# A change to a kernel

A Trainium2 kernel in raw Bass. Each change is traced through the code before it is run; then its result is given, and at the end why.

## The inputs

From the reference program:

~~~python
kernel_name = 'mk_gnn_preln_d2_gnn_r64_96c50f'
~~~

The reference program's inputs, by name, type and shape:

~~~text
x: float32 [50000, 128]
src: int32 [12500]
dst: int32 [12500]
edge_attr_128: float32 [12500, 128]
edge_weight1: float32 [12500, 1]
L0_gnn_W_in: float32 [128, 128]
L0_gnn_b_in: float32 [128]
L0_gnn_Wq: float32 [2, 128, 128]
L0_gnn_bq: float32 [2, 128]
L0_gnn_Wk: float32 [2, 128, 128]
L0_gnn_bk: float32 [2, 128]
L0_gnn_Wv: float32 [2, 128, 128]
L0_gnn_bv: float32 [2, 128]
L0_gnn_We: float32 [2, 1, 128]
L0_gnn_Wskip: float32 [2, 128, 128]
L0_gnn_bskip: float32 [2, 128]
L0_gnn_Wbeta: float32 [2, 384, 1]
L0_gnn_bn_gamma: float32 [2, 128]
L0_gnn_bn_beta: float32 [2, 128]
L1_gnn_u: float32 [64, 128]
L1_gnn_W1a: float32 [256, 256]
L1_gnn_b1a: float32 [256]
L1_gnn_W1b: float32 [256, 128]
L1_gnn_b1b: float32 [128]
L1_gnn_W2a: float32 [384, 256]
L1_gnn_b2a: float32 [256]
L1_gnn_W2b: float32 [256, 128]
L1_gnn_b2b: float32 [128]
~~~

## The kernel

This version passes the check below. Parts that the changes do not touch are left out, as marked.

~~~python
from collections import namedtuple
from contextlib import ExitStack, contextmanager
import concourse.bass as bass
from concourse import mybir
ALU = mybir.AluOpType
ACT = mybir.ActivationFunctionType
F32 = mybir.dt.float32
I32 = mybir.dt.int32
NODES, EDGES, D, HEADS, LAYERS = 50000, 12500, 128, 4, 2
HD = D // HEADS
TILE, TILES = 125, 4
CH = TILE * TILES
NCHUNK, ECHUNK = NODES // CH, EDGES // CH
# ... lines 14 to 16 left out
MAPW = 16
NOWHERE = 1 << 20
AHEAD = 16
def Group(**named):
    return namedtuple("Group", named)(**named)
def made(k):
    return k + AHEAD + 1
def pipeline(eng, n, unroll, stages, peel=0):
# ... lines 25 to 27 left out
        for lag, stage in stages:
# ... lines 29 to 40 left out
def phase(nc, name):
    sems, begin = [], []
    def sem(n, at=0):
        sems.append(nc.alloc_semaphore(f"{name}_{n}"))
# ... lines 45 to 47 left out
    def start(eng):
        for s, at in begin:
            eng.sem_inc(s, at)
# ... lines 51 to 62 left out
def hold(sp, seen, sem, value):
    sp.wait_ge(sem, value)
    sp.sem_inc(seen, 1)
def rows_of(table, row0):
    return table[bass.ds(row0, CH), :].rearrange("(p j) f -> p (j f)", j=TILES)
def cols_of(table, col0, n=CH):
    return table[:, bass.ds(col0, n)]
# ... lines 70 to 75 left out
def move_rows(eng, out, in_, sem, n=16):
    eng.dma_start(out[0:SPLIT], in_[0:SPLIT]).then_inc(sem, n)
    eng.dma_start(out[SPLIT:TILE], in_[SPLIT:TILE]).then_inc(sem, n)
def flat(buf, q):
    return buf[:, q].rearrange("p j f -> p (j f)")
def tile_cols(t, j, ordered):
    return t[:, j:CH:TILES] if ordered else t[:, j * TILE:(j + 1) * TILE]
def by_tile(ps):
    return ps[:, 0:CH].rearrange("f (j p) -> f j p", j=TILES)
def in_order(t, ordered):
    return t.rearrange("f (p j) -> f j p", j=TILES) if ordered else t.rearrange("f (j p) -> f j p", j=TILES)
def prepare(nc, a, w, scratch):
    with phase(nc, "prep") as ph, nc.Block() as block:
        loaded, ones_made, pool_made = ph.count("loaded"), ph.count("ones_made"), ph.count("pool_made")
# ... lines 90 to 106 left out
        ps = ph.ps("small")
# ... lines 108 to 111 left out
            def load(dst, src):
                sp.dma_start(dst, src).then_inc(loaded, 16)
                n_loads.append(1)
# ... lines 115 to 174 left out
        def _(dve):
# ... lines 176 to 201 left out
            dve.sem_inc(dve_made, 99 - n)
        @block.tensor
        def _(pe):
            pe.wait_ge(loaded, all_loaded)
# ... lines 206 to 208 left out
            last.then_inc(pe_made, 1)
# ... lines 210 to 213 left out
            for h in range(2):
                last = pe.matmul(psg[:, 300 + h:301 + h], w2u[:, h * 128:(h + 1) * 128], ucol[:], start=True, stop=True)
            last.then_inc(pe_made, 1)
def norm_stats(dve, x, st, stats_made):
    for j in range(x.shape[1]):
        last = dve.bn_stats(st[:, j], x[:, j])
    last.then_inc(stats_made, 1)
def norm_aggr(dve, st, mv, stats_seen, aggr_made):
    dve.sem_inc(stats_seen, 1)
    for j in range(st.shape[1]):
        last = dve.bn_aggr(mv[:, j], st[:, j])
    last.then_inc(aggr_made, 1)
def norm_bias(dve, nb, mv, rstd, sem):
    dve.scalar_tensor_tensor(out=nb, in0=mv[:, :, 0], scalar=-1.0, in1=rstd, op0=ALU.mult, op1=ALU.mult).then_inc(sem, 1)
def norm_relu(act, xn, x, rstd, nb, sem):
    for j in range(x.shape[1]):
        last = act.activation(xn[:, j], x[:, j], ACT.Relu, bias=nb[:, j:j + 1], scale=rstd[:, j:j + 1])
    last.then_inc(sem, 1)
def to_T(pe, ps, rows, ident, sem):
    for j in range(TILES):
        last = pe.transpose(ps[:, j * TILE:(j + 1) * TILE], rows[:, j], ident[0:TILE, 0:TILE])
    last.then_inc(sem, 1)
def to_rows(pe, ps, t, ident, ordered, sem):
# ... lines 237 to 339 stand in the diff
                    pe.wait_ge(m.xn, made(k))
                    pe.wait_ge(m.h0, made(k - 2))
                    to_T(pe, psT[q % 2], xn[:, q % 2], w.ident, m.xT)
                def first(k, q, r):
                    pe.wait_ge(m.h0, made(k))
                    pe.wait_ge(m.h1, made(k - 2))
# ... lines 346 to 370 stand in the diff
        agg = ph.sb("agg", [128, 3, 2])
        sq = ph.sb("sq", [128, 3])
        tmp = ph.sb("tmp", [128, 8])
        rs = ph.sb("rs", [128, 4])
        ratio = EDGES / NODES
        @block.vector
        def _(dve):
            n = 0
# ... lines 379 to 383 left out
            after(dve.bn_aggr(agg[:, 0], w.ystats[:]))
            after(dve.bn_aggr(agg[:, 1], w.wends[:]))
            after(dve.bn_aggr(agg[:, 2], w.ends[:]))
            after(dve.tensor_tensor(sq[:], agg[:, :, 0], agg[:, :, 0], ALU.mult))
            after(dve.tensor_tensor(sq[:], sq[:], agg[:, :, 1], ALU.add))
            after(dve.tensor_tensor(tmp[:, 0:1], agg[:, 1, 0:1], agg[:, 2, 0:1], ALU.subtract))
            after(dve.scalar_tensor_tensor(out=tmp[:, 1:2], in0=tmp[:, 0:1], scalar=ratio, in1=agg[:, 0, 0:1], op0=ALU.mult, op1=ALU.add))
# ... lines 391 to 396 left out
            after(dve.tensor_tensor(w.bn[:, 0:1], w.gamma[:, l:l + 1], rs[:, 1:2], ALU.mult))
            after(dve.tensor_tensor(tmp[:, 6:7], tmp[:, 1:2], w.bn[:, 0:1], ALU.mult))
            after(dve.tensor_tensor(w.bn[:, 1:2], w.beta[:, l:l + 1], tmp[:, 6:7], ALU.subtract))
        @block.gpsimd
        def _(pool):
            pool.wait_ge(done, 12)
            pool.tensor_tensor(rs[:, 1:2], rs[:, 0:1], w.power[:, 0:1], ALU.pow).then_inc(pool_done, 1)
def dense_second(nc, a, w, scratch):
    U = 8
    with phase(nc, "second") as ph:
        yin = ph.sb("yin", [128, U, CH])
        hin = ph.sb("hin", [128, U, CH])
        act1 = ph.sb("act1", [128, 2, CH])
        h2 = ph.sb("h2", [128, U, CH])
        rows = ph.sb("rows", [TILE, U, TILES, D])
        sig = ph.sb("sig", [128, 2, CH])
        y = ph.sb("y", [128, U, CH])
        psR = [ph.ps(f"psR{s}") for s in range(2)]
        psX = [ph.ps(f"psX{s}") for s in range(2)]
# ... lines 416 to 426 stand in the diff
                    hold(sp, ph.seen, m.h2, made(2 * t + 1 - U))
                    sp.dma_start(pair_cols(hin, q), cols_of(scratch.hT, t * 2 * CH, 2 * CH)).then_inc(h_loaded[q], 16)
                def store_rows(t, q, r):
                    hold(sp, ph.seen, m.rows, made(2 * t + 1))
                    dst = pair_rows(scratch.h2, t * 2 * CH)
                    sp.dma_start(dst[0:SPLIT], pair(rows, q)[0:SPLIT]).then_inc(rows_stored[q], 16)
                    sp.dma_start(dst[SPLIT:TILE], pair(rows, q)[SPLIT:TILE]).then_inc(rows_stored2[q], 16)
                def store_y(t, q, r):
# ... lines 435 to 440 stand in the diff
            @block.scalar
            def _(act):
                def bn(k, q, r):
                    act.wait_ge(y_loaded[q // 2], 16 * r + 16)
                    act.wait_ge(m.h2, made(k - 2))
                    act.activation(act1[:, q % 2], yin[:, q], ACT.Relu, bias=w.bn[:, 1:2], scale=w.bn[:, 0:1]).then_inc(m.bn, 1)
                def make_rows(k, q, r):
                    act.wait_ge(m.turned, made(k))
                    act.wait_ge(rows_stored[q // 2], 16 * r + 16)
                    act.wait_ge(rows_stored2[q // 2], 16 * r + 16)
                    act.copy(flat(rows, q), psR[q % 2][0:TILE]).then_inc(m.rows, 1)
                def make_sig(k, q, r):
                    act.wait_ge(m.xz, made(k))
# ... lines 454 to 461 stand in the diff
                    dve.wait_ge(m.xz, made(k - U))
                    dve.tensor_tensor(h2[:, q], act1[:, q % 2], hin[:, q], ALU.add).then_inc(m.h2, 1)
                def make_y(k, q, r):
                    dve.wait_ge(m.sig, made(k))
                    dve.wait_ge(m.ystats, made(k - U))
                    dve.wait_ge(y_stored[q // 2], 16 * r + 16)
                    dve.scalar_tensor_tensor(out=y[:, q], in0=psX[q % 2][:, 0:CH], scalar=w.bskip[:, 1:2],
                                             in1=sig[:, q % 2], op0=ALU.add, op1=ALU.mult).then_inc(m.y, 1)
# ... lines 470 to 476 stand in the diff
                    pe.wait_ge(m.rows, made(k - 2))
                    to_rows(pe, psR[q % 2], h2[:, q], w.ident, False, m.turned)
                def skip(k, q, r):
                    pe.wait_ge(m.h2, made(k))
                    pe.wait_ge(m.y, made(k - 2))
                    pe.matmul(psZ[q % 2][:, 0:CH], w.gate_h[:, 1], h2[:, q], start=True, stop=True)
                    pe.matmul(psX[q % 2][:, 0:CH], w.Wskip[:, 1], h2[:, q], start=True, stop=True).then_inc(m.xz, 1)
                pipeline(pe, NCHUNK, U, [(2, skip), (2, turn)])
def dense_last(nc, a, w, scratch, out):
    U = 8
    with phase(nc, "last") as ph:
# ... lines 488 to 493 left out
        xn = ph.sb("xn", [TILE, 2, TILES, D])
        st = ph.sb("st", [TILE, 4, TILES, 6])
        mv = ph.sb("mv", [TILE, 4, TILES, 2])
        ve = ph.sb("ve", [TILE, 4, TILES])
        rstd = ph.sb("rstd", [TILE, 4, TILES])
        nb = ph.sb("nb", [TILE, 4, TILES])
# ... lines 500 to 502 left out
        psR, psT = ([ph.ps(f"{n}{s}") for s in range(2)] for n in ("psR", "psT"))
        psH = [ph.ps(f"psH{h}") for h in range(2)]
        psO = [ph.ps(f"psO{s}") for s in range(2)]
        y_loaded, x_loaded = ph.loaded("y_loaded", 4), ph.loaded("x_loaded", 4)
# ... lines 507 to 510 left out
        with nc.Block() as block:
            @block.sync
            def _(sp):
                ph.start(sp)
                def load(t, q, r):
                    hold(sp, ph.seen, m.bn, made(2 * t + 1 - U))
                    sp.dma_start(pair_cols(yin, q), cols_of(scratch.yT, t * 2 * CH, 2 * CH)).then_inc(y_loaded[q], 16)
                    hold(sp, ph.seen, m.xh, made(2 * t + 1 - U))
                    move_rows(sp, pair(hin, q), pair_rows(scratch.h2, t * 2 * CH), x_loaded[q])
                    move_rows(sp, pair(xin, q), pair_rows(a["x"], t * 2 * CH), x_loaded[q])
# ... lines 521 to 540 left out
                def make_xn(k, q, r):
                    act.wait_ge(m.nb, made(k))
                    act.wait_ge(m.xT, made(k - 2))
                    norm_relu(act, xn[:, q % 2], x1[:, q], rstd[:, q % 4], nb[:, q % 4], m.xn)
# ... lines 545 to 579 left out
                def stats(k, q, r):
                    dve.wait_ge(m.x1, made(k))
                    dve.wait_ge(m.aggr, made(k - 4))
                    norm_stats(dve, x1[:, q], st[:, q % 4], m.stats)
                def aggr(k, q, r):
                    dve.wait_ge(m.stats, made(k))
                    dve.wait_ge(m.xn, made(k - 4))
                    norm_aggr(dve, st[:, q % 4], mv[:, q % 4], m.seen, m.aggr)
                def bias(k, q, r):
                    dve.wait_ge(m.rstd, made(k))
                    dve.wait_ge(m.xn, made(k - 4))
                    norm_bias(dve, nb[:, q % 4], mv[:, q % 4], rstd[:, q % 4], m.nb)
# ... lines 592 to 603 left out
            def _(pe):
                def turn(k, q, r):
                    pe.wait_ge(m.bn, made(k))
                    pe.wait_ge(m.x1, made(k - 2))
                    to_rows(pe, psR[q % 2], act1[:, q % 2], w.ident, False, m.turned)
                def turn_back(k, q, r):
                    pe.wait_ge(m.xn, made(k))
                    pe.wait_ge(m.g, made(k - 2))
                    to_T(pe, psT[q % 2], xn[:, q % 2], w.ident, m.xT)
                def hidden(k, q, r):
# ... lines 614 to 616 left out
                    for h in range(2):
                        last = pe.matmul(psH[h][:, 0:CH], w.W2a[:, 0, h * 128:(h + 1) * 128], g[:, q % 2], start=True, stop=True)
                    last.then_inc(m.hidden, 1)
                def output(k, q, r):
# ... lines 621 to 623 left out
                    for j in range(TILES):
                        for h in range(2):
                            last = pe.matmul(psO[q % 2][0:TILE, j * D:(j + 1) * D], tile_cols(hid[:, q % 4, h], j, False), w.W2b[:, h],
                                             start=(h == 0), stop=(h == 1))
                    last.then_inc(m.o_ps, 1)
                pipeline(pe, NCHUNK, U, [(1, turn), (8, hidden), (6, turn_back), (10, output)])
def by_edge(t):
    return t.rearrange("f (p j) -> f j p", j=TILES)
def edge_window(scratch, col0):
    return scratch.dst_pad[0:1, bass.ds(col0, CH + 2)].to_broadcast([128, CH + 2])
def index_slot(table, e0):
    return table[bass.ds(e0, CH)].rearrange("(p j) -> p j", j=TILES)
def gather(pool, seen, rows, table, index, sem):
    pool.sem_inc(seen, 1)
    for j in range(TILES):
        pool.indirect_dma_start(rows[:, j], None, table, bass.IndirectOffsetOnAxis(index[:, j:j + 1], 0),
                                bounds_check=table.shape[0] - 1, oob_is_err=False).then_inc(sem, 16)
def scatter_ends(pool, seen, table, rows, index, sem):
    pool.sem_inc(seen, 1)
# ... lines 643 to 793 stand in the diff
    with phase(nc, f"att{l}") as ph:
        hd, hs = ph.sb("hd", [128, U, CH]), ph.sb("hs", [128, U, CH])
        ew = ph.sb("ew", [1, U, CH])
        win = ph.sb("win", [128, U, CH + 2], I32)
        qs, prod = ph.sb("qs", [128, 2, CH]), ph.sb("prod", [128, 2, CH])
        cont, apart = ph.sb("cont", [128, U, CH + 1]), ph.sb("apart", [128, 2, CH])
        mx = ph.sb("mx", [128, 2, CH + 1])
# ... lines 801 to 805 left out
        psQ, psK, psA, psX, psZ = (ph.ps(n) for n in ("psQ", "psK", "psA", "psX", "psZ"))
        psV = [ph.ps(f"psV{s}") for s in range(2)]
        in_loaded = ph.loaded("in_loaded", U)
        idx = ph.sb("idx", [TILE, U, TILES], I32)
        idx_loaded, moved = ph.loaded("idx_loaded", U), ph.loaded("moved", U)
        if l == 0:
            er = ph.sb("er", [TILE, U, TILES, MAPW], I32)
        else:
            rows = ph.sb("rows", [TILE, U, TILES, D])
            psT = ph.ps("psT")
# ... lines 816 to 819 left out
        with nc.Block() as block:
            @block.sync
            def _(sp):
                ph.start(sp)
                def load_index(k, q, r):
                    hold(sp, ph.seen, m.xT if l else m.scattered, made(k - U))
                    sp.dma_start(idx[:, q], index_slot(scratch.src_row if l else scratch.end_index, k * CH)).then_inc(idx_loaded[q], 16)
                    if l == 0:
                        sp.dma_start(er[:, q].rearrange("p j w -> p (j w)"), scratch.edge_row[bass.ds(k * CH, CH), :].rearrange(
                            "(p j) w -> p (j w)", j=TILES)).then_inc(idx_loaded[q], 16)
                def load(k, q, r):
                    hold(sp, ph.seen, m.gated, made(k - U))
                    sp.dma_start(hd[:, q], cols_of(scratch.hdT, k * CH)).then_inc(in_loaded[q], 16)
# ... lines 833 to 846 left out
                def turn(k, q, r):
                    pe.wait_ge(moved[q], 16 * TILES * (r + 1))
                    pe.wait_ge(m.hs, made(k - 1))
                    to_T(pe, psT, rows[:, q], w.ident, m.xT)
# ... lines 851 to 867 left out
                def skip(k, q, r):
                    pe.wait_ge(m.dx, made(k - 1))
                    pe.wait_ge(m.th, made(k - 1))
                    pe.matmul(psX[:, 0:CH], w.Wskip[:, l], hd[:, q], start=True, stop=True)
                    pe.matmul(psZ[:, 0:CH], w.gate_h[:, l], hd[:, q], start=True, stop=False).then_inc(m.xz, 1)
# ... lines 873 to 878 left out
                def fetch(k, q, r):
                    pool.wait_ge(idx_loaded[q], 16 * r + 16)
                    pool.wait_ge(m.xT, made(k - U))
                    gather(pool, ph.seen, rows[:, q], scratch.h2, idx[:, q], moved[q])
# ... lines 883 to 997 left out
    U = 6
    with phase(nc, f"upd{l}") as ph:
        yn, hd, yw = (ph.sb(n, [128, U, CH]) for n in ("yn", "hd", "yw"))
        xd = ph.sb("xd", [TILE, U, TILES, D])
        win = ph.sb("win", [128, U, CH + 2], I32)
        cont = ph.sb("cont", [128, U, CH])
        yb, act1, actw, sig, yw2, ywn = (ph.sb(n, [128, 2, CH]) for n in ("yb", "act1", "actw", "sig", "yw2", "ywn"))
        hn, hw = ph.sb("hn", [128, U, CH]), ph.sb("hw", [128, U, CH])
        rows = ph.sb("rows", [TILE, U, TILES, D])
        psR = [ph.ps(f"psR{s}") for s in range(2)]
        psX = [ph.ps(f"psX{s}") for s in range(2)]
        psZ = [ph.ps(f"psZ{s}") for s in range(2)]
# ... lines 1010 to 1013 left out
        table = scratch.h2 if l == 0 else scratch.x1
# ... lines 1015 to 1102 left out
def edge_last(nc, a, w, scratch, out):
    U = 4
    N2 = 2 * TILES
    with phase(nc, "elast") as ph:
        si, ends = (ph.sb(n, [TILE, U, TILES], I32) for n in ("si", "ends"))
# ... lines 1108 to 1110 left out
        xn = ph.sb("xn", [TILE, 2, N2, D])
        st = ph.sb("st", [TILE, U, N2, 6])
        mv = ph.sb("mv", [TILE, U, N2, 2])
        ve = ph.sb("ve", [TILE, U, N2])
        rstd, nb = ph.sb("rstd", [TILE, U, N2]), ph.sb("nb", [TILE, U, N2])
        g = ph.sb("g", [128, U, 2, CH])
        eT = ph.sb("eT", [128, 2, CH])
        win = ph.sb("win", [128, U, CH + 2], I32)
        cont, cnt = ph.sb("cont", [128, 2, CH]), ph.sb("cnt", [128, 2, CH])
# ... lines 1120 to 1125 left out
        psT = [ph.ps(f"psT{s}") for s in range(2)]
# ... lines 1127 to 1129 left out
        idx_loaded, ends_loaded, x_loaded, ea_loaded, run_loaded = (
            ph.loaded(n, U) for n in ("idx_loaded", "ends_loaded", "x_loaded", "ea_loaded", "run_loaded"))
        moved, placed = ph.loaded("moved", U), ph.loaded("placed", U)
# ... lines 1133 to 1135 left out
        per = 16 * TILES
        with nc.Block() as block:
# ... lines 1138 to 1159 left out
                def fetch(k, q, r):
                    pool.wait_ge(idx_loaded[q], 16 * r + 16)
                    pool.wait_ge(m.xn, made(k - U))
                    gather(pool, ph.seen, x[:, q, TILES:N2], scratch.x1, si[:, q], moved[q])
# ... lines 1164 to 1187 left out
                def stats(k, q, r):
                    dve.wait_ge(moved[q], per * r + per)
                    dve.wait_ge(x_loaded[q], 16 * r + 16)
                    dve.wait_ge(m.aggr, made(k - U))
                    norm_stats(dve, x[:, q], st[:, q], m.stats)
                def aggr(k, q, r):
                    dve.wait_ge(m.stats, made(k))
                    dve.wait_ge(m.xn, made(k - U))
                    norm_aggr(dve, st[:, q], mv[:, q], m.aggr_seen, m.aggr)
                def bias(k, q, r):
                    dve.wait_ge(m.rstd, made(k))
                    dve.wait_ge(m.xn, made(k - U))
                    norm_bias(dve, nb[:, q], mv[:, q], rstd[:, q], m.nb)
# ... lines 1201 to 1282 left out
            def _(act):
                def make_xn(k, q, r):
                    act.wait_ge(m.nb, made(k))
                    act.wait_ge(m.xT, made(k - 2))
                    norm_relu(act, xn[:, q % 2], x[:, q], rstd[:, q], nb[:, q], m.xn)
# ... lines 1288 to 1292 left out
                def make_msg(k, q, r):
                    act.wait_ge(m.psm, made(k))
                    act.wait_ge(m.tot, made(k - 2))
                    act.activation(msg[:, q % 2], psM[:, 0:CH], ACT.Identity, bias=w.b1b[:, 0:1]).then_inc(m.msg, 1)
                def make_eT(k, q, r):
                    act.wait_ge(m.eaT, made(k))
                    act.wait_ge(m.hidden, made(k - 2))
                    act.activation(by_edge(eT[:, q % 2]), by_tile(psT[0]), ACT.Identity).then_inc(m.eT, 1)
                def half(k, q, r):
                    act.wait_ge(m.hidden, made(k))
                    act.wait_ge(m.psm, made(k - 2))
                    act.activation(hid[:, q % 2, 0], psH[0][:, 0:CH], ACT.Relu, bias=w.b1a[:, 0:1]).then_inc(m.hid0, 1)
                def half2(k, q, r):
                    act.wait_ge(m.hidden2, made(k))
                    act.wait_ge(m.o_ps, made(k - 2))
                    act.activation(hid2[:, q % 2, 0], psG[0][:, 0:CH], ACT.Relu, bias=w.b2u[:, 0:1]).then_inc(m.hid20, 1)
                pipeline(act, ECHUNK, U, [(3, make_g), (2, make_xn), (4, make_msg), (3, make_eT), (5, half2), (3, half)])
def program(nc, a, out):
    dram = lambda n, s, d=F32: nc.dram_tensor(n, s, d, kind="Internal").ap()
    scratch = Group(
        dst_pad=dram("dst_pad", (1, EDGES + 2), I32), end_index=dram("end_index", (EDGES,), I32),
        node_map=dram("node_map", (NODES, MAPW), I32), edge_row=dram("edge_row", (EDGES, MAPW), I32),
        src_row=dram("src_row", (EDGES,), I32),
        hT=dram("hT", (128, NODES)), yT=dram("yT", (128, NODES)),
        h2=dram("h2_rows", (NODES + EDGES, D)), x1=dram("x1_rows", (NODES + EDGES, D)),
        xd=dram("xd_rows", (EDGES, D)), x1d=dram("x1d_rows", (EDGES, D)),
        hdT=dram("hdT", (128, EDGES)), hsT=dram("hsT", (128, EDGES)), ydT=dram("ydT", (128, EDGES)),
        ywT=dram("ywT", (128, EDGES)))
    with ExitStack() as ctx:
        sb = lambda n, s, d=F32: ctx.enter_context(nc.sbuf_tensor(n, s, d))
        L = LAYERS
        w = Group(
            W_in=sb("W_in", [128, D]), Wq=sb("Wq", [128, L, D]), Wk=sb("Wk", [128, L, D]), Wv=sb("Wv", [128, L, D]),
            Wskip=sb("Wskip", [128, L, D]), We=sb("We", [1, L, D]), gate_h=sb("gate_h", [128, L, D]),
            gate_out=sb("gate_out", [128, L, D]), heads=sb("heads", [128, D]), ident=sb("ident", [128, 128]),
            W1a=sb("W1a", [128, 2, 256]), W1b=sb("W1b", [128, 2, D]), W2a=sb("W2a", [128, 2, 256]),
            W2b=sb("W2b", [128, 2, D]), b_in=sb("b_in", [128, 1]), bq=sb("bq", [128, L]), bk=sb("bk", [128, L]),
            bv=sb("bv", [128, L]), bskip=sb("bskip", [128, L]), gamma=sb("gamma", [128, L]), beta=sb("beta", [128, L]),
            gate_b=sb("gate_b", [128, L]), gate_bh=sb("gate_bh", [128, L]), b1a=sb("b1a", [128, 2]),
            b1b=sb("b1b", [128, 1]), b2u=sb("b2u", [128, 2]), b2b=sb("b2b", [TILE, D]),
            power=sb("power", [128, 2 * TILES]), eps=sb("eps", [128, 2 * TILES]), two=sb("two", [128, 1]),
# ... lines 1334 to 1342 stand in the diff
        attention(nc, a, w, scratch, 1)
        batch_norm_params(nc, w, 1)
        edge_update(nc, a, w, scratch, 1)
        dense_last(nc, a, w, scratch, out)
        edge_last(nc, a, w, scratch, out)
_INS = ['x', 'src', 'dst', 'edge_attr_128', 'edge_weight1', 'L0_gnn_W_in', 'L0_gnn_b_in', 'L0_gnn_Wq', 'L0_gnn_bq',
        'L0_gnn_Wk', 'L0_gnn_bk', 'L0_gnn_Wv', 'L0_gnn_bv', 'L0_gnn_We', 'L0_gnn_Wskip', 'L0_gnn_bskip',
        'L0_gnn_Wbeta', 'L0_gnn_bn_gamma', 'L0_gnn_bn_beta', 'L1_gnn_u', 'L1_gnn_W1a', 'L1_gnn_b1a', 'L1_gnn_W1b',
# ... lines 1351 to 1365 left out
~~~

## The check

Each version is built for the chip and then run in the instruction-level simulator with its race detector on. The run must end, and the outputs must be finite and agree with the reference within bounds. A version can fail by a data race, a semaphore race, a deadlock, NaN or inf, wrong values, a read of memory that it has not written, or a refusal by the build. The simulator fills memory that was never written with NaN and refuses most reads of bytes that still belong to an earlier tile.

## Change 1, to the kernel above

~~~diff
--- before.py
+++ after.py
@@ -237,103 +237,134 @@
     for j in range(TILES):
         last = pe.transpose(ps[0:TILE, j * D:(j + 1) * D], tile_cols(t, j, ordered), ident[:])
     last.then_inc(sem, 1)
-def dense_first(nc, a, w, scratch):
-    U = 4
+def first_layer_in(nc, a, w, scratch):
+    U, DST, SRC = 6, 4, 5
+    chunks = NCHUNK + 2 * ECHUNK
     with phase(nc, "first") as ph:
+        index = ph.sb("index", [TILE, 2, TILES], I32)
         x = ph.sb("x", [TILE, U, TILES, D])
         xn = ph.sb("xn", [TILE, 2, TILES, D])
         st = ph.sb("st", [TILE, 2, TILES, 6])
-        mv = ph.sb("mv", [TILE, 2, TILES, 2])
-        ve = ph.sb("ve", [TILE, 2, TILES])
-        rstd = ph.sb("rstd", [TILE, 2, TILES])
-        nb = ph.sb("nb", [TILE, 2, TILES])
-        h0 = ph.sb("h0", [128, 2, CH])
-        h1 = ph.sb("h1", [128, U, CH])
-        sig = ph.sb("sig", [128, 2, CH])
-        y = ph.sb("y", [128, U, CH])
-        psT = [ph.ps(f"psT{s}") for s in range(2)]
-        psW = [ph.ps(f"psW{s}") for s in range(2)]
-        psX = [ph.ps(f"psX{s}") for s in range(2)]
-        psZ = [ph.ps(f"psZ{s}") for s in range(2)]
+        mv = ph.sb("mv", [TILE, U, TILES, 2])
+        ve, rstd, nb = (ph.sb(n, [TILE, U, TILES]) for n in ("ve", "rstd", "nb"))
+        h0, sig = ph.sb("h0", [128, 2, CH]), ph.sb("sig", [128, 2, CH])
+        h1, y = ph.sb("h1", [128, U, CH]), ph.sb("y", [128, U, CH])
+        win = ph.sb("win", [128, CH + 2], I32)
+        cont, ywn = ph.sb("cont", [128, CH]), ph.sb("ywn", [128, CH])
+        psT, psW, psX, psZ = ([ph.ps(f"{n}{s}") for s in range(2)] for n in ("psT", "psW", "psX", "psZ"))
         x_loaded = ph.loaded("x_loaded", U)
+        index_loaded, win_loaded = ph.loaded("index_loaded", 2), ph.count("win_loaded")
+        xd_stored = ph.stored("xd_stored", 1)[0]
         h1_stored, y_stored = ph.stored("h1_stored", U), ph.stored("y_stored", U)
-        src, src_row = ph.sb("src", [TILE, NCHUNK], I32), ph.sb("src_row", [TILE, NCHUNK], I32)
-        si, entry = ph.sb("si", [TILE, U, 1], I32), ph.sb("entry", [TILE, U, MAPW], I32)
-        src_loaded, src_stored, looked_up = ph.count("src_loaded"), ph.count("src_stored"), ph.loaded("looked_up", U)
-        names = "si row stats seen aggr eps rstd nb xn xT h0 w_in h1 xz sig y ystats".split()
-        m = Group(**{n: ph.stage(n + "_made") for n in names})
+        names = "stats seen aggr eps rstd nb xn xT h0 w_in h1 xz sig y ystats cont ywn"
+        m = Group(**{n: ph.stage(n + "_made") for n in names.split()})
+        x_full = lambda q: 32 if q < DST else 16 * TILES
+        def chunk(q, r):
+            return (4 * r + q) * CH if q < DST else r * CH
         with nc.Block() as block:
             @block.sync
             def _(sp):
                 ph.start(sp)
-                sp.dma_start(src[:], a["src"].rearrange("(p t) -> p t", t=NCHUNK)).then_inc(src_loaded, 16)
                 def load(k, q, r):
-                    hold(sp, ph.seen, m.xn, made(k - U))
-                    move_rows(sp, flat(x, q), rows_of(a["x"], k * CH), x_loaded[q])
+                    if q < DST:
+                        hold(sp, ph.seen, m.xn, made(k - U))
+                        move_rows(sp, flat(x, q), rows_of(a["x"], chunk(q, r)), x_loaded[q])
+                    if q == 1:
+                        hold(sp, ph.seen, m.stats, made(k - U + DST - 1))
+                        sp.dma_start(index[:, 0], index_slot(a["dst"], r * CH)).then_inc(index_loaded[0], 16)
+                    if q == 3:
+                        hold(sp, ph.seen, m.stats, made(k - U + SRC - 3))
+                        sp.dma_start(index[:, 1], index_slot(a["src"], r * CH)).then_inc(index_loaded[1], 16)
+                def store_x(k, q, r):
+                    if q == DST:
+                        hold(sp, ph.seen, x_loaded[q], x_full(q) * (r + 1))
+                        move_rows(sp, rows_of(scratch.xd, r * CH), flat(x, q), xd_stored)
+                def load_window(k, q, r):
+                    if q == DST:
+                        hold(sp, ph.seen, m.ywn, made(r - 1))
+                        sp.dma_start(win[:], edge_window(scratch, r * CH)).then_inc(win_loaded, 16)
                 def store_h(k, q, r):
+                    table = scratch.hT if q < DST else scratch.hdT if q == DST else scratch.hsT
                     hold(sp, ph.seen, m.h1, made(k))
-                    sp.dma_start(cols_of(scratch.hT, k * CH), h1[:, q]).then_inc(h1_stored[q], 16)
+                    sp.dma_start(cols_of(table, chunk(q, r)), h1[:, q]).then_inc(h1_stored[q], 16)
                 def store_y(k, q, r):
-                    hold(sp, ph.seen, m.y, made(k))
-                    sp.dma_start(cols_of(scratch.yT, k * CH), y[:, q]).then_inc(y_stored[q], 16)
-                pipeline(sp, NCHUNK, U, [(0, load), (7, store_h), (9, store_y)])
-                sp.wait_ge(m.row, made(NCHUNK - 1))
-                sp.dma_start(scratch.src_row.rearrange("(p t) -> p t", t=NCHUNK), src_row[:]).then_inc(src_stored, 16)
-                sp.wait_ge(src_stored, 16)
+                    if q != SRC:
+                        hold(sp, ph.seen, m.y, made(k))
+                        sp.dma_start(cols_of(scratch.yT if q < DST else scratch.ywT, chunk(q, r)), y[:, q]).then_inc(y_stored[q], 16)
+                pipeline(sp, chunks, U, [(0, load), (2, store_x), (8, load_window), (10, store_h), (14, store_y)])
+                sp.wait_ge(xd_stored, 16 + 32 * ECHUNK)
                 for q in range(U):
-                    sp.wait_ge(h1_stored[q], 16 + 16 * (NCHUNK // U))
-                    sp.wait_ge(y_stored[q], 16 + 16 * (NCHUNK // U))
+                    sp.wait_ge(h1_stored[q], 16 + 16 * (chunks // U))
+                    if q != SRC:
+                        sp.wait_ge(y_stored[q], 16 + 16 * (chunks // U))
+            @block.gpsimd
+            def _(pool):
+                def fetch(k, q, r):
+                    if q < 2:
+                        return
+                    end, half = (q - 2) // 2, q % 2
+                    to = DST + end
+                    pool.wait_ge(index_loaded[end], 16 * r + 16)
+                    pool.wait_ge(m.xn, made(k - q + to - U))
+                    if end == 0:
+                        pool.wait_ge(xd_stored, 32 * r + 16)
+                    pool.sem_inc(ph.seen, 1)
+                    for j in (2 * half, 2 * half + 1):
+                        pool.indirect_dma_start(x[:, to, j], None, a["x"], bass.IndirectOffsetOnAxis(index[:, end, j:j + 1], 0),
+                                                bounds_check=NODES - 1, oob_is_err=False).then_inc(x_loaded[to], 16)
+                def make_rstd(k, q, r):
+                    pool.wait_ge(m.aggr, made(k))
+                    pool.wait_ge(m.xn, made(k - U))
+                    pool.tensor_tensor(ve[:, q], mv[:, q, :, 1], w.eps[0:TILE, 0:TILES], ALU.add).then_inc(m.eps, 1)
+                    pool.wait_ge(m.eps, made(k))
+                    pool.tensor_tensor(rstd[:, q], ve[:, q], w.power[0:TILE, 0:TILES], ALU.pow).then_inc(m.rstd, 1)
+                pipeline(pool, chunks, U, [(3, make_rstd), (0, fetch)])
             @block.vector
             def _(dve):
-                def take_index(k, q, r):
-                    dve.wait_ge(m.row, made(k - U))
-                    dve.tensor_copy(si[:, q], src[:, bass.ds(k, 1)]).then_inc(m.si, 1)
-                def take_row(k, q, r):
-                    dve.wait_ge(looked_up[q], 16 * r + 16)
-                    dve.tensor_copy(src_row[:, bass.ds(k, 1)], entry[:, q, 0:1]).then_inc(m.row, 1)
                 def stats(k, q, r):
-                    dve.wait_ge(x_loaded[q], 32 * r + 32)
+                    dve.wait_ge(x_loaded[q], x_full(q) * (r + 1))
                     dve.wait_ge(m.aggr, made(k - 2))
                     norm_stats(dve, x[:, q], st[:, q % 2], m.stats)
                 def aggr(k, q, r):
                     dve.wait_ge(m.stats, made(k))
-                    dve.wait_ge(m.xn, made(k - 2))
-                    norm_aggr(dve, st[:, q % 2], mv[:, q % 2], m.seen, m.aggr)
+                    dve.wait_ge(m.xn, made(k - U))
+                    norm_aggr(dve, st[:, q % 2], mv[:, q], m.seen, m.aggr)
                 def bias(k, q, r):
                     dve.wait_ge(m.rstd, made(k))
-                    dve.wait_ge(m.xn, made(k - 2))
-                    norm_bias(dve, nb[:, q % 2], mv[:, q % 2], rstd[:, q % 2], m.nb)
+                    dve.wait_ge(m.xn, made(k - U))
+                    norm_bias(dve, nb[:, q], mv[:, q], rstd[:, q], m.nb)
                 def make_h1(k, q, r):
                     dve.wait_ge(m.w_in, made(k))
                     dve.wait_ge(m.xz, made(k - U))
                     dve.wait_ge(h1_stored[q], 16 * r + 16)
                     dve.tensor_scalar(h1[:, q], psW[q % 2][:, 0:CH], w.b_in[:, 0:1], 0.0, ALU.add, ALU.max).then_inc(m.h1, 1)
                 def make_y(k, q, r):
+                    if q == SRC:
+                        dve.sem_inc(m.y, 1)
+                        return
                     dve.wait_ge(m.sig, made(k))
                     dve.wait_ge(m.ystats, made(k - U))
                     dve.wait_ge(y_stored[q], 16 * r + 16)
                     dve.scalar_tensor_tensor(out=y[:, q], in0=psX[q % 2][:, 0:CH], scalar=w.bskip[:, 0:1],
                                              in1=sig[:, q % 2], op0=ALU.add, op1=ALU.mult).then_inc(m.y, 1)
                 def ystats(k, q, r):
+                    if q == SRC:
+                        dve.sem_inc(m.ystats, 1)
+                        return
+                    if q < DST:
+                        dve.wait_ge(m.y, made(k))
+                        dve.bn_stats(w.ystats[:, bass.ds((4 * r + q) * 6, 6)], y[:, q]).then_inc(m.ystats, 1)
+                        return
+                    dve.wait_ge(win_loaded, 16 * r + 16)
+                    dve.wait_ge(m.ywn, made(r - 1))
+                    dve.tensor_tensor(cont[:], win[:, 2:CH + 2], win[:, 1:CH + 1], ALU.is_equal).then_inc(m.cont, 1)
+                    dve.wait_ge(m.cont, made(r))
                     dve.wait_ge(m.y, made(k))
-                    dve.bn_stats(w.ystats[:, bass.ds(k * 6, 6)], y[:, q]).then_inc(m.ystats, 1)
-                dve.wait_ge(src_loaded, 16)
-                pipeline(dve, NCHUNK, U, [(0, take_index), (3, take_row), (1, bias), (0, stats), (4, make_h1), (0, aggr), (6, make_y), (7, ystats)])
-            @block.gpsimd
-            def _(pool):
-                def make_rstd(k, q, r):
-                    pool.wait_ge(m.aggr, made(k))
-                    pool.wait_ge(m.xn, made(k - 2))
-                    pool.tensor_tensor(ve[:, q % 2], mv[:, q % 2, :, 1], w.eps[0:TILE, 0:TILES], ALU.add).then_inc(m.eps, 1)
-                    pool.wait_ge(m.eps, made(k))
-                    pool.tensor_tensor(rstd[:, q % 2], ve[:, q % 2], w.power[0:TILE, 0:TILES], ALU.pow).then_inc(m.rstd, 1)
-                def look_up(k, q, r):
-                    pool.wait_ge(m.si, made(k))
-                    pool.wait_ge(m.row, made(k - U))
-                    pool.sem_inc(ph.seen, 1)
-                    pool.indirect_dma_start(entry[:, q], None, scratch.node_map, bass.IndirectOffsetOnAxis(si[:, q], 0),
-                                            bounds_check=NODES - 1, oob_is_err=False).then_inc(looked_up[q], 16)
-                pipeline(pool, NCHUNK, U, [(0, make_rstd), (0, look_up)])
+                    dve.wait_ge(m.ystats, made(k - 1))
+                    dve.scalar_tensor_tensor(out=ywn[:], in0=cont[:], scalar=-1.0, in1=y[:, q], op0=ALU.add, op1=ALU.mult).then_inc(m.ywn, 1)
+                    dve.wait_ge(m.ywn, made(r))
+                    dve.bn_stats(w.wends[:, bass.ds(r * 6, 6)], ywn[:]).then_inc(m.ystats, 1)
+                pipeline(dve, chunks, U, [(4, bias), (9, make_h1), (2, stats), (12, make_y), (2, aggr), (13, ystats)])
             @block.tensor
             def _(pe):
                 def turn(k, q, r):
@@ -346,25 +377,34 @@
                     pe.matmul(psW[q % 2][:, 0:CH], w.W_in[:], h0[:, q % 2], start=True, stop=True).then_inc(m.w_in, 1)
                 def skip(k, q, r):
                     pe.wait_ge(m.h1, made(k))
+                    if q == SRC:
+                        pe.sem_inc(m.xz, 1)
+                        return
                     pe.wait_ge(m.y, made(k - 2))
                     pe.matmul(psZ[q % 2][:, 0:CH], w.gate_h[:, 0], h1[:, q], start=True, stop=True)
                     pe.matmul(psX[q % 2][:, 0:CH], w.Wskip[:, 0], h1[:, q], start=True, stop=True).then_inc(m.xz, 1)
-                pipeline(pe, NCHUNK, U, [(0, turn), (1, first), (3, skip)])
+                pipeline(pe, chunks, U, [(6, turn), (8, first), (10, skip)])
             @block.scalar
             def _(act):
                 def make_xn(k, q, r):
                     act.wait_ge(m.nb, made(k))
                     act.wait_ge(m.xT, made(k - 2))
-                    norm_relu(act, xn[:, q % 2], x[:, q], rstd[:, q % 2], nb[:, q % 2], m.xn)
+                    norm_relu(act, xn[:, q % 2], x[:, q], rstd[:, q], nb[:, q], m.xn)
                 def make_h0(k, q, r):
                     act.wait_ge(m.xT, made(k))
                     act.wait_ge(m.w_in, made(k - 2))
-                    act.activation(h0[:, q % 2], psT[q % 2][:, 0:CH], ACT.Identity).then_inc(m.h0, 1)
+                    if q < DST:
+                        act.activation(h0[:, q % 2], psT[q % 2][:, 0:CH], ACT.Identity).then_inc(m.h0, 1)
+                    else:
+                        act.activation(by_edge(h0[:, q % 2]), by_tile(psT[q % 2]), ACT.Identity).then_inc(m.h0, 1)
                 def make_sig(k, q, r):
                     act.wait_ge(m.xz, made(k))
+                    if q == SRC:
+                        act.sem_inc(m.sig, 1)
+                        return
                     act.wait_ge(m.y, made(k - 2))
                     act.activation(sig[:, q % 2], psZ[q % 2][:, 0:CH], ACT.Sigmoid, bias=w.gate_b[:, 0:1]).then_inc(m.sig, 1)
-                pipeline(act, NCHUNK, U, [(0, make_xn), (1, make_h0), (4, make_sig)])
+                pipeline(act, chunks, U, [(7, make_h0), (5, make_xn), (11, make_sig)])
 def batch_norm_params(nc, w, l):
     with phase(nc, f"bn{l}") as ph, nc.Block() as block:
         done, pool_done = ph.count("dve_done"), ph.count("pool_done")
@@ -416,11 +456,15 @@
         psZ = [ph.ps(f"psZ{s}") for s in range(2)]
         y_loaded, h_loaded = ph.loaded("y_loaded", U // 2), ph.loaded("h_loaded", U // 2)
         rows_stored, rows_stored2, y_stored = (ph.stored(n, U // 2) for n in ("rows_stored", "rows_stored2", "y_stored"))
-        m = Group(**{n: ph.stage(n + "_made") for n in "bn h2 turned rows xz sig y ystats".split()})
+        src, src_row = ph.sb("src", [TILE, NCHUNK], I32), ph.sb("src_row", [TILE, NCHUNK], I32)
+        si, entry = ph.sb("si", [TILE, U, 1], I32), ph.sb("entry", [TILE, U, MAPW], I32)
+        src_loaded, src_stored, looked_up = ph.count("src_loaded"), ph.count("src_stored"), ph.loaded("looked_up", U)
+        m = Group(**{n: ph.stage(n + "_made") for n in "si row bn h2 turned rows xz sig y ystats".split()})
         with nc.Block() as block:
             @block.sync
             def _(sp):
                 ph.start(sp)
+                sp.dma_start(src[:], a["src"].rearrange("(p t) -> p t", t=NCHUNK)).then_inc(src_loaded, 16)
                 def load(t, q, r):
                     hold(sp, ph.seen, m.bn, made(2 * t + 1 - U))
                     sp.dma_start(pair_cols(yin, q), cols_of(scratch.yT, t * 2 * CH, 2 * CH)).then_inc(y_loaded[q], 16)
@@ -435,6 +479,9 @@
                     hold(sp, ph.seen, m.y, made(2 * t + 1))
                     sp.dma_start(cols_of(scratch.yT, t * 2 * CH, 2 * CH), pair_cols(y, q)).then_inc(y_stored[q], 16)
                 pipeline(sp, NCHUNK // 2, U // 2, [(0, load), (5, store_rows), (6, store_y)])
+                sp.wait_ge(m.row, made(NCHUNK - 1))
+                sp.dma_start(scratch.src_row.rearrange("(p t) -> p t", t=NCHUNK), src_row[:]).then_inc(src_stored, 16)
+                sp.wait_ge(src_stored, 16)
                 for sems in (rows_stored, rows_stored2, y_stored):
                     for q in range(U // 2):
                         sp.wait_ge(sems[q], 16 + 16 * len(range(q, NCHUNK // 2, U // 2)))
@@ -454,8 +501,23 @@
                     act.wait_ge(m.y, made(k - 2))
                     act.activation(sig[:, q % 2], psZ[q % 2][:, 0:CH], ACT.Sigmoid, bias=w.gate_b[:, 1:2]).then_inc(m.sig, 1)
                 pipeline(act, NCHUNK, U, [(3, make_sig), (0, bn), (3, make_rows)])
+            @block.gpsimd
+            def _(pool):
+                def look_up(k, q, r):
+                    pool.wait_ge(m.si, made(k))
+                    pool.wait_ge(m.row, made(k - U))
+                    pool.sem_inc(ph.seen, 1)
+                    pool.indirect_dma_start(entry[:, q], None, scratch.node_map, bass.IndirectOffsetOnAxis(si[:, q], 0),
+                                            bounds_check=NODES - 1, oob_is_err=False).then_inc(looked_up[q], 16)
+                pipeline(pool, NCHUNK, U, [(0, look_up)])
             @block.vector
             def _(dve):
+                def take_index(k, q, r):
+                    dve.wait_ge(m.row, made(k - U))
+                    dve.tensor_copy(si[:, q], src[:, bass.ds(k, 1)]).then_inc(m.si, 1)
+                def take_row(k, q, r):
+                    dve.wait_ge(looked_up[q], 16 * r + 16)
+                    dve.tensor_copy(src_row[:, bass.ds(k, 1)], entry[:, q, 0:1]).then_inc(m.row, 1)
                 def make_h2(k, q, r):
                     dve.wait_ge(m.bn, made(k))
                     dve.wait_ge(h_loaded[q // 2], 16 * r + 16)
@@ -470,7 +532,8 @@
                 def ystats(k, q, r):
                     dve.wait_ge(m.y, made(k))
                     dve.bn_stats(w.ystats[:, bass.ds(k * 6, 6)], y[:, q]).then_inc(m.ystats, 1)
-                pipeline(dve, NCHUNK, U, [(1, make_h2), (4, make_y), (5, ystats)])
+                dve.wait_ge(src_loaded, 16)
+                pipeline(dve, NCHUNK, U, [(0, take_index), (3, take_row), (1, make_h2), (4, make_y), (5, ystats)])
             @block.tensor
             def _(pe):
                 def turn(k, q, r):
@@ -643,151 +706,6 @@
     for j in range(TILES):
         pool.indirect_dma_start(table, bass.IndirectOffsetOnAxis(index[:, j:j + 1], 0), rows[:, j], None,
                                 bounds_check=table.shape[0] - 1, oob_is_err=False).then_inc(sem, 16)
-def edge_first(nc, a, w, scratch):
-    U = 4
-    N2 = 2 * TILES
-    with phase(nc, "efirst") as ph:
-        di, si = (ph.sb(n, [TILE, U, TILES], I32) for n in ("di", "si"))
-        x = ph.sb("x", [TILE, U, N2, D])
-        xn = ph.sb("xn", [TILE, 2, N2, D])
-        st = ph.sb("st", [TILE, U, N2, 6])
-        mv = ph.sb("mv", [TILE, U, N2, 2])
-        ve = ph.sb("ve", [TILE, U, N2])
-        rstd = ph.sb("rstd", [TILE, U, N2])
-        nb = ph.sb("nb", [TILE, U, N2])
-        h0 = ph.sb("h0", [128, 2, 2, CH])
-        h1 = ph.sb("h1", [128, U, 2, CH])
-        win = ph.sb("win", [128, U, CH + 2], I32)
-        cont = ph.sb("cont", [128, 2, CH])
-        sig = ph.sb("sig", [128, 2, CH])
-        yw = ph.sb("yw", [128, U, CH])
-        ywn = ph.sb("ywn", [128, CH])
-        psT = [ph.ps(f"psT{s}") for s in range(2)]
-        psW = [ph.ps(f"psW{s}") for s in range(2)]
-        psX, psZ = ([ph.ps(f"{n}{s}") for s in range(2)] for n in ("psX", "psZ"))
-        idx_loaded, win_loaded = ph.loaded("idx_loaded", U), ph.loaded("win_loaded", U)
-        moved = ph.loaded("moved", U)
-        xd_stored, hd_stored, hs_stored, yw_stored = (ph.stored(n, U) for n in ("xd_stored", "hd_stored", "hs_stored", "yw_stored"))
-        names = "stats aggr_seen aggr eps rstd nb xn xT h0 w_in h1d h1s xz sig yw cont ywn ywstats"
-        m = Group(**{n: ph.stage(n + "_made") for n in names.split()})
-        per = 16 * 2 * TILES
-        with nc.Block() as block:
-            @block.sync
-            def _(sp):
-                ph.start(sp)
-                def load(k, q, r):
-                    hold(sp, ph.seen, m.stats, made(k - U))
-                    sp.dma_start(di[:, q], index_slot(a["dst"], k * CH)).then_inc(idx_loaded[q], 16)
-                    sp.dma_start(si[:, q], index_slot(a["src"], k * CH)).then_inc(idx_loaded[q], 16)
-                def load_window(k, q, r):
-                    hold(sp, ph.seen, m.cont, made(k - U))
-                    sp.dma_start(win[:, q], edge_window(scratch, k * CH)).then_inc(win_loaded[q], 16)
-                def store_x(k, q, r):
-                    hold(sp, ph.seen, moved[q], per * r + per)
-                    move_rows(sp, rows_of(scratch.xd, k * CH), x[:, q, 0:TILES].rearrange("p j f -> p (j f)"), xd_stored[q])
-                def store_h(k, q, r):
-                    hold(sp, ph.seen, m.h1d, made(k))
-                    sp.dma_start(cols_of(scratch.hdT, k * CH), h1[:, q, 0]).then_inc(hd_stored[q], 16)
-                    hold(sp, ph.seen, m.h1s, made(k))
-                    sp.dma_start(cols_of(scratch.hsT, k * CH), h1[:, q, 1]).then_inc(hs_stored[q], 16)
-                def store_y(k, q, r):
-                    hold(sp, ph.seen, m.yw, made(k))
-                    sp.dma_start(cols_of(scratch.ywT, k * CH), yw[:, q]).then_inc(yw_stored[q], 16)
-                pipeline(sp, ECHUNK, U, [(0, load), (4, load_window), (3, store_x), (7, store_h), (9, store_y)])
-                for q in range(U):
-                    n = len(range(q, ECHUNK, U))
-                    sp.wait_ge(moved[q], per * n)
-                    sp.wait_ge(xd_stored[q], 16 + 32 * n)
-                    for sems in (hd_stored, hs_stored, yw_stored):
-                        sp.wait_ge(sems[q], 16 + 16 * n)
-            @block.gpsimd
-            def _(pool):
-                def fetch(k, q, r):
-                    pool.wait_ge(idx_loaded[q], 32 * r + 32)
-                    pool.wait_ge(m.xn, made(k - U))
-                    pool.wait_ge(xd_stored[q], 32 * r + 16)
-                    gather(pool, ph.seen, x[:, q, 0:TILES], a["x"], di[:, q], moved[q])
-                    gather(pool, ph.seen, x[:, q, TILES:N2], a["x"], si[:, q], moved[q])
-                def make_rstd(k, q, r):
-                    pool.wait_ge(m.aggr, made(k))
-                    pool.wait_ge(m.xn, made(k - U))
-                    pool.tensor_tensor(ve[:, q], mv[:, q, :, 1], w.eps[0:TILE, 0:N2], ALU.add).then_inc(m.eps, 1)
-                    pool.wait_ge(m.eps, made(k))
-                    pool.tensor_tensor(rstd[:, q], ve[:, q], w.power[0:TILE, 0:N2], ALU.pow).then_inc(m.rstd, 1)
-                pipeline(pool, ECHUNK, U, [(2, make_rstd), (0, fetch)])
-            @block.vector
-            def _(dve):
-                def stats(k, q, r):
-                    dve.wait_ge(moved[q], per * r + per)
-                    dve.wait_ge(m.aggr, made(k - U))
-                    norm_stats(dve, x[:, q], st[:, q], m.stats)
-                def aggr(k, q, r):
-                    dve.wait_ge(m.stats, made(k))
-                    dve.wait_ge(m.xn, made(k - U))
-                    norm_aggr(dve, st[:, q], mv[:, q], m.aggr_seen, m.aggr)
-                def bias(k, q, r):
-                    dve.wait_ge(m.rstd, made(k))
-                    dve.wait_ge(m.xn, made(k - U))
-                    norm_bias(dve, nb[:, q], mv[:, q], rstd[:, q], m.nb)
-                def make_h1(k, q, r):
-                    dve.wait_ge(m.w_in, made(k))
-                    dve.wait_ge(m.xz, made(k - U))
-                    dve.wait_ge(hd_stored[q], 16 * r + 16)
-                    dve.wait_ge(hs_stored[q], 16 * r + 16)
-                    dve.tensor_scalar(h1[:, q, 0], psW[0][:, 0:CH], w.b_in[:, 0:1], 0.0, ALU.add, ALU.max).then_inc(m.h1d, 1)
-                    dve.tensor_scalar(h1[:, q, 1], psW[1][:, 0:CH], w.b_in[:, 0:1], 0.0, ALU.add, ALU.max).then_inc(m.h1s, 1)
-                def make_cont(k, q, r):
-                    dve.wait_ge(win_loaded[q], 16 * r + 16)
-                    dve.wait_ge(m.ywn, made(k - 2))
-                    dve.tensor_tensor(cont[:, q % 2], win[:, q, 2:CH + 2], win[:, q, 1:CH + 1], ALU.is_equal).then_inc(m.cont, 1)
-                def make_yw(k, q, r):
-                    dve.wait_ge(m.sig, made(k))
-                    dve.wait_ge(yw_stored[q], 16 * r + 16)
-                    dve.scalar_tensor_tensor(out=yw[:, q], in0=psX[q % 2][:, 0:CH], scalar=w.bskip[:, 0:1],
-                                             in1=sig[:, q % 2], op0=ALU.add, op1=ALU.mult).then_inc(m.yw, 1)
-                    dve.wait_ge(m.yw, made(k))
-                    dve.wait_ge(m.cont, made(k))
-                    dve.wait_ge(m.ywstats, made(k - 1))
-                    dve.scalar_tensor_tensor(out=ywn[:], in0=cont[:, q % 2], scalar=-1.0, in1=yw[:, q], op0=ALU.add, op1=ALU.mult).then_inc(m.ywn, 1)
-                    dve.wait_ge(m.ywn, made(k))
-                    dve.bn_stats(w.wends[:, bass.ds(k * 6, 6)], ywn[:]).then_inc(m.ywstats, 1)
-                pipeline(dve, ECHUNK, U, [(2, bias), (5, make_h1), (0, stats), (0, aggr), (7, make_cont), (7, make_yw)])
-            @block.tensor
-            def _(pe):
-                def turn(k, q, r):
-                    pe.wait_ge(m.xn, made(k))
-                    pe.wait_ge(m.h0, made(k - 1))
-                    for j in range(N2):
-                        last = pe.transpose(psT[j // TILES][:, (j % TILES) * TILE:(j % TILES + 1) * TILE], xn[:, q % 2, j], w.ident[0:TILE, 0:TILE])
-                    last.then_inc(m.xT, 1)
-                def first(k, q, r):
-                    pe.wait_ge(m.h0, made(k))
-                    pe.wait_ge(m.h1s, made(k - 1))
-                    for s in range(2):
-                        last = pe.matmul(psW[s][:, 0:CH], w.W_in[:], h0[:, q % 2, s], start=True, stop=True)
-                    last.then_inc(m.w_in, 1)
-                def skip(k, q, r):
-                    pe.wait_ge(m.h1d, made(k))
-                    pe.wait_ge(m.yw, made(k - 2))
-                    pe.matmul(psZ[q % 2][:, 0:CH], w.gate_h[:, 0], h1[:, q, 0], start=True, stop=True)
-                    pe.matmul(psX[q % 2][:, 0:CH], w.Wskip[:, 0], h1[:, q, 0], start=True, stop=True).then_inc(m.xz, 1)
-                pipeline(pe, ECHUNK, U, [(4, first), (3, turn), (6, skip)])
-            @block.scalar
-            def _(act):
-                def make_xn(k, q, r):
-                    act.wait_ge(m.nb, made(k))
-                    act.wait_ge(m.xT, made(k - 2))
-                    norm_relu(act, xn[:, q % 2], x[:, q], rstd[:, q], nb[:, q], m.xn)
-                def make_h0(k, q, r):
-                    act.wait_ge(m.xT, made(k))
-                    act.wait_ge(m.w_in, made(k - 2))
-                    act.activation(by_edge(h0[:, q % 2, 0]), by_tile(psT[0]), ACT.Identity)
-                    act.activation(by_edge(h0[:, q % 2, 1]), by_tile(psT[1]), ACT.Identity).then_inc(m.h0, 1)
-                def make_sig(k, q, r):
-                    act.wait_ge(m.xz, made(k))
-                    act.wait_ge(m.yw, made(k - 2))
-                    act.activation(sig[:, q % 2], psZ[q % 2][:, 0:CH], ACT.Sigmoid, bias=w.gate_b[:, 0:1]).then_inc(m.sig, 1)
-                pipeline(act, ECHUNK, U, [(3, make_h0), (2, make_xn), (6, make_sig)])
 def attention(nc, a, w, scratch, l):
     U = 6
     D0 = 2 * l
@@ -1334,9 +1252,8 @@
             ystats=sb("ystats", [128, 6 * NCHUNK]), ends=sb("ends", [128, 6 * ECHUNK]), wends=sb("wends", [128, 6 * ECHUNK]),
             bn=sb("bn", [128, 2]))
         prepare(nc, a, w, scratch)
-        edge_first(nc, a, w, scratch)
+        first_layer_in(nc, a, w, scratch)
         attention(nc, a, w, scratch, 0)
-        dense_first(nc, a, w, scratch)
         batch_norm_params(nc, w, 0)
         edge_update(nc, a, w, scratch, 0)
         dense_second(nc, a, w, scratch)
~~~

### Trace

1. Hunks in order.
 - `first_layer_in` replaces `dense_first`: U=6, `chunks` = 100 + 50 = 150. Slots 0-3 are node chunks, slot 4 is dst, slot 5 is src. Touches `index`, `x`, `mv`, `ve`, `rstd`, `nb`, `h1`, `y`, single `win`/`cont`/`ywn`, eight PSUM tiles, and semaphores `x_loaded`, `index_loaded`, `win_loaded`, `xd_stored`.
 - Pool gains `fetch`. DVE, PE and ACT gain bare `sem_inc` for slot 5 on `m.y`, `m.ystats`, `m.xz`, `m.sig`.
 - `dense_second` gains the `src`/`si`/`entry`/`src_row` lookup.
 - `edge_first` is deleted, and `program` calls the new phase before `attention(0)`.

2. Coverage. 150 = 6·25, so r runs 0..24. `chunk(q, r)` gives nodes 4r+q: 0..3 at r=0, 48..51 at r=12, 96..99 at r=24. Slots 4 and 5 give edge chunk r, 0..24. `w.ystats` receives 100 groups and `w.wends` 25, matching their shapes. The column order for edges comes from `by_edge(h0[:, q % 2])` from `by_tile(psT[q % 2])`, as in the deleted phase. `index_slot` and `rows_of` both use (p j), so `xd` keeps edge order.

3. Space. Per partition: x 12288, xn 4096, h0+sig 8000, h1+y 24000, win 2008, cont+ywn 4000, small ones under 1 KiB, near 55 KB. Eight PSUM tiles, of which 500 fp32 or 2000 bytes each are used, one bank each.

4. Does `index` survive its gathers? Slot 0 is rewritten at k=6r+1 after `m.stats, made(k - U + DST - 1)`, which is stats(6r-2), the previous dst chunk. Slot 1 is rewritten at k=6r+3 after stats(6r-1), the previous src chunk. Each of those stats waited `x_full(q) * (r + 1)` = 64(r+1), four gathers of 16. The gathers had landed, so the index was free. Pool waits 16r+16 on a semaphore whose next load cannot yet be issued, so the value is exact.

5. Is `x[4]` overwritten while it is stored? `fetch` at q=2,3 waits xn(6r-2) and `xd_stored, 32 * r + 16`. The count starts at 16 and each store adds 32, so r=1 requires 48 and r=24 requires 784. The final wait is 816. Slot 5 waits xn(6r-1). For end 0, q=2 writes j 0,1 and q=3 writes j 2,3; end 1 does the same at q=4,5. Every tile is written before stats.

6. Deadlock. With step = k + lag, most waits point to an equal or earlier step. `fetch` does not: at pool step 6r+2 it waits xn(6r-2), an ACT step 6r+3 event. That needs nb(6r-2), the first item of DVE step 6r+2, whose rstd is on pool step 6r+1. DVE step 6r+1 needs stats(6r-1), fed by pool step 6r-1. ACT's h0(6r-4) needs turn at PE step 6r+2, which needs xn(6r-4) and h0(6r-6). Nothing returns to fetch(6r+2). For q=4, xn(6r-1) needs rstd on pool step 6r+2, also earlier.

7. Two more tight places. skip(k) waits y(k-2), PE step k+10 against DVE step k+10. Before that y, DVE needs bias(k+6) from pool step k+9, h1(k+1) from PE step k+9 and stats(k+8) from loads or gathers no later than step k+8; none needs skip(k). SP's store_x(6r+4) at step 6r+6 needs gathers of pool step 6r+3. The window load at step k+8 needs ywn(r-1) at DVE step k+7. No cycle appears.

8. Small norm buffers. `aggr` writes `mv[:, q]` after xn(k-6), and pool and bias read it before that xn. `ve`, `rstd` and `nb` follow the same rule. `st` keeps two slots with `m.aggr, made(k - 2)`. Pool's read of `ve` has `m.eps, made(k)` between the two instructions, so the pool cores' lack of a barrier is covered.

9. Single `win`, `cont`, `ywn`. The window load r waits ywn(r-1), after `cont` read `win`. `cont` is rewritten after `m.ywn, made(r - 1)`. `ywn` is rewritten after `m.ystats, made(k - 1)`, with k-1 = 6r+3, a count that includes the earlier bn_stats of `ywn`. DVE waits `m.cont`, `m.y`, `m.ywn` before each dependent read.

10. PSUM. psW[q%2] is rewritten after h1(k-2). psX/psZ wait y(k-2). At q=1, k-2 is the src chunk, which did not use psX[1]; its last user was q=3. The count for made(k-2) includes y of q=3 and q=4, so the bank is drained.

11. Can a bare increment stand in for a pending one? `dve.sem_inc(m.y, 1)` at 6r+5 follows y(6r+4), whose `.then_inc(m.y, 1)` fires on completion. SP's store_y waits made(6r+4) and would read `y[:, 4]` early if the bare one came first. The Trainium skill's PSUM page says a sequencer-only increment waits for dispatch, not completion. No DVE wait between the two names y(6r+4).

12. How near is it? Between them DVE issues four aggr, one ystats, bias, h1 and four stats: eleven engine instructions on a strict FIFO that the Trainium skill's sequencer page gives depth 8. With that many behind it, y(6r+4) has left the queue and its successors have run before `sem_inc` is reached. For `m.ystats`, the next step likewise puts more than ten instructions between.

13. The same question for PE and ACT. PE's `sem_inc(m.xz, 1)` comes after four transposes, `first` and `pe.wait_ge(m.h1, made(k))`, on a 64-deep queue, so depth does not close it. ACT places h0(k+4) and four xn activations between, which is only five. These are separated in time rather than by a wait. A formal reading leaves the increments unordered; the printed lines do not settle how a `sem_inc` of the same engine is ordered against its earlier `.then_inc`. This remains an open risk.

14. `dense_second`. `node_map` must be complete; the lookup moved later than its old place after `attention(0)`, and `src_row` is first used in printed code by attention with l=1, after this phase. `si` is rewritten after row(k-8), whose gather landed through `looked_up[q]`; `entry` waits the same. SP stores `src_row` after made(99) and waits `src_stored`. DVE waits `src_loaded` before the first copy. take_row at lag 3 follows look_up at lag 0, and look_up waits only si(k) and row(k-8).

15. Deleted phase's outputs. `xd`, `hdT`, `hsT`, `ywT` and `w.wends` are all written by the new phase, and the end waits cover xd, every h1 slot and y slots 0-4. `y_stored[5]` has no store. `hT`, `yT` and `w.ystats` are now written before attention(0); lines of attention are left out, and no printed line there writes them.

16. Weighing. Data, counts, space and progress all close. The riskiest new access is the gather into `x[:, to, j]`, closed by `pool.wait_ge(xd_stored, 32 * r + 16)` with the xn wait. The remaining danger is the bare increments on counted stages, which would show as a semaphore race. Engine work lies between each pair, so the forecast is a pass with substantial doubt.

Verdict before the run: it passes the check (chance of passing: 60 in 100).

### Result

The version failed with a semaphore race.

~~~text
SemaphoreRace: PE (I-1770) increments semaphore 134:first_xz_made from 21 to 22 and is not ordered after Activation (I-2022)'s wait for it >= 20, which can be met by PE (I-1742) (incremented it to 20) and also by this update: on hardware the wait may pass after either.
~~~

## Trying a fix

Step 13 found this: PE's bare `pe.sem_inc(m.xz, 1)` at k=5 (21 to 22) is unordered behind k=3's matmul increment to 20, `made(3)`. Each bare increment, steps 11 and 12's included, needs its own semaphore's `made(k - 1)` wait, ordering it behind the counted increments.

~~~diff
--- before.py
+++ after.py
@@ -341,4 +341,5 @@
                 def make_y(k, q, r):
                     if q == SRC:
+                        dve.wait_ge(m.y, made(k - 1))
                         dve.sem_inc(m.y, 1)
                         return
@@ -350,4 +351,5 @@
                 def ystats(k, q, r):
                     if q == SRC:
+                        dve.wait_ge(m.ystats, made(k - 1))
                         dve.sem_inc(m.ystats, 1)
                         return
@@ -379,4 +381,5 @@
                     pe.wait_ge(m.h1, made(k))
                     if q == SRC:
+                        pe.wait_ge(m.xz, made(k - 1))
                         pe.sem_inc(m.xz, 1)
                         return
@@ -401,4 +404,5 @@
                     act.wait_ge(m.xz, made(k))
                     if q == SRC:
+                        act.wait_ge(m.sig, made(k - 1))
                         act.sem_inc(m.sig, 1)
                         return
~~~

At k=5 the PE wait asks for 21, so both earlier matmul increments have landed before 22 is written. The other three streams close alike. Each wait names work already issued on the same engine, so no new cycle arises, and no count or space total changes. What remains is a fault behind the first one: the gathers into `x`, the moved lookup, or lines left out. Chance of passing: 83 in 100.

The patched version passed the check.

The pass bears out the missing order and shows that four waits leave the run free of deadlock; the patched version was not run on a chip. The patch cures the fault and keeps the merged phase. Each slot-5 pass now holds its engine's later issue until the previous chunk's operation completes. Only the `m.xz` hunk answers the message; no run tested the `m.y`, `m.ystats` and `m.sig` hunks alone. The try says that each bare increment needs its own wait; the pass shows only that the four together suffice.

## Why change 1 failed

An increment that a `>=` wait did not count, but that could also meet it, must be ordered after that wait, or after the increments that the wait counted. The race detector applies this rule, and the PSUM page of the Trainium skill supports it: a sequencer increment follows dispatch, not completion. A chip could be harmed, since ACT may read `psZ[1]` while or before it is written. How often is not run. In `dense_first`, every `skip` had the `m.y` wait and an increment attached to its matmul.

The trace in hindsight. Step 13 reached the place: "so depth does not close it". It then left the question as "separated in time rather than by a wait", and step 16 turned that into a pass. Step 11 already had the deciding rule from the PSUM page.

Step 13 also listed `pe.wait_ge(m.h1, made(k))` without tracing it. h1(5) needs nothing from PE later than `first(5)`, which precedes `skip(3)`. Only twelve PE instructions stand between `skip(3)` and the bare increment, against a queue of 64. That count takes the stages of a step in the order listed; part of `pipeline`'s body is left out. The early `return` above `pe.wait_ge(m.y, made(k - 2))` was printed and never weighed.

Step 12 took eleven DVE instructions and a depth of 8 as an order; that is a distance, with no wait on the earlier completion.

Step 10 is right at q=1: made(5) on `m.y` cannot be reached before y(3) and y(4) complete. It did not look at q=0, where `skip(6)` waits for made(4): y(3) and the bare increment could reach that count while y(4) still read `psX[0]`. The patched version closes this too, because its bare increment on `m.y` waits for y(4) first.

To carry over. When a skipped loop slot keeps its count with a bare `sem_inc` on a semaphore that engine instructions raise at completion, find what orders it after the completions that an earlier wait counts, or after that wait itself; a number of instructions in between is not such an order.
